# A change to a kernel

A Trainium2 kernel in raw Bass. Each change is traced through the code before it is run; then its result is given, and at the end why.

## The inputs

From the reference program:

~~~python
kernel_name = 'mk_adaln_attn_ffn_d1_seqx_r8_05dfe0'
~~~

The reference program's inputs, by name, type and shape:

~~~text
x: float32 [32, 128, 128]
cond_512: float32 [32, 64]
L0_cond_weight: float32 [128, 128]
L0_cond_bias: float32 [128]
L0_cond_affine_w: float32 [128, 64]
L0_cond_affine_b: float32 [128]
L0_attn_W_in: float32 [128, 128]
L0_attn_b_in: float32 [128]
L0_attn_W_out: float32 [128, 128]
L0_attn_b_out: float32 [128]
L0_attn_decay: float32 []
L0_attn_mix: float32 []
L0_cond2_k_aff_w: float32 [128, 64]
L0_cond2_k_aff_b: float32 [128]
L0_cond2_k_w: float32 [128, 128]
L0_cond2_k_b: float32 [128]
L0_cond2_o_aff_w: float32 [128, 64]
L0_cond2_o_aff_b: float32 [128]
L0_cond2_o_w: float32 [128, 128]
L0_cond2_o_b: float32 [128]
L0_ffn_gate_w: float32 [128, 8]
L0_ffn_w1: float32 [8, 128, 512]
L0_ffn_b1: float32 [8, 512]
L0_ffn_w2: float32 [8, 512, 128]
L0_ffn_b2: float32 [8, 128]
~~~

## The kernel

This version passes the check below. Parts that the changes do not touch are left out, as marked.

~~~python
from contextlib import ExitStack
import concourse.bass as bass
from concourse import mybir
F32 = mybir.dt.float32
U32 = mybir.dt.uint32
ALU = mybir.AluOpType
ACT = mybir.ActivationFunctionType
AX = mybir.AxisListType.X
P = 128
CLAMP = 256.0
EPS = 1e-8
def adaln_attn_ffn(
    nc, x, cond, cw, c_bias, c_affw, c_affb, w_in, b_in, w_out, b_out, decay, mix,
    k_affw, k_affb, k_w, k_b, o_affw, o_affb, o_w, o_b, gate_w, w1, b1, w2, b2, out,
):
    B, L, C = x.shape
    WD = cond.shape[1]
    NE, _, F = w1.shape
    H, D = 16, C // 16
    assert L == P and C == P and D == 8
    G = 4
    GT = G * L
    NG = B // G
    NO = H // 2 + 1
    WRAP = H // 2
    UW = WRAP + H
    NLO = 3
    KQ = 4
    NCH = H // KQ
    FK = F // P
    T = B * L
    CAP = T + P
    NS = (T + NE * (P - 1)) // P
    RW = 2 * C + 2
    CZ, CX, CWT, CID = 0, C, 2 * C, 2 * C + 1
    SKIP = 2 * T
    xg = x.rearrange("(g k) t c -> g t k c", k=G)
    out_rows = out.rearrange("b t c -> (b t) c")
    rows_dram = nc.dram_tensor("expert_rows", (NE * CAP + P, RW), F32, kind="Internal").ap()
    with ExitStack() as ctx:
        def sb(name, shape, dt=F32):
            return ctx.enter_context(nc.sbuf_tensor(name, shape, dt))
        def sem(name):
            return ctx.enter_context(nc.semaphore(name))
        bank = [ctx.enter_context(nc.psum_tensor(f"bank{i}", [P, 512], F32)) for i in range(6)]
        ps_e = ctx.enter_context(nc.psum_tensor("ps_e", [P, H, G, H], F32))
        ps_a, ps_b, ps_av, ps_c, ps_d, ps_l = bank
        ps_h, ps_hT = bank[0:3], bank[3:6]
        pair = ps_e[:, :, :, :].rearrange("p o k h -> p (o k h)")
# ... lines 50 to 61 left out
        affs = sb("affs", [P, 3, WD])
        affsT = sb("affsT", [WD, 3, P])
        condt = sb("condt", [B, WD])
        condT = sb("condT", [WD, B])
        vec = sb("vec", [P, 8])
        scal = sb("scal", [P, 4])
        decayt = sb("decayt", [P, L])
        mods = sb("mods", [P, 3, 2, B])
        styles, demod = mods[:, :, 0, :], mods[:, :, 1, :]
        mod_a = [sb(f"mod_a{p}", [P, 2, 2, G]) for p in range(2)]
        mod_c = [sb(f"mod_c{p}", [P, 2, G]) for p in range(2)]
        styles2 = sb("styles2", [P, 3, B])
# ... lines 74 to 82 left out
        b2s = sb("b2s", [P, NE, C])
        x_in = [sb(f"x_in{p}", [P, G, C]) for p in range(2)]
        xT = sb("xT", [P, GT])
        xm = sb("xm", [P, GT])
        yaff = sb("yaff", [P, GT])
        ypad = sb("ypad", [P, G, L + 1])
        ymix = sb("ymix", [P, GT])
# ... lines 90 to 98 left out
        U = sb("U", [P, NO, G, UW])
# ... lines 100 to 150 left out
        s_sty_ps = sem("sty_ps")
        s_sty_sb = sem("sty_sb")
        s_sq_sb = sem("sq_sb")
        s_dem_ps = sem("dem_ps")
# ... lines 155 to 157 left out
        s_setup_done = sem("setup_done")
        s_xT_ps = sem("xT_ps")
        s_xT_sb = sem("xT_sb")
        s_xm_sb = sem("xm_sb")
        s_y_ps = sem("y_ps")
        s_y_aff = sem("y_aff")
        s_y_clip = sem("y_clip")
        s_y_mix = sem("y_mix")
# ... lines 166 to 169 left out
        s_o_ps = sem("o_ps")
        s_x2_sb = sem("x2_sb")
        s_x2t_ps = sem("x2t_ps")
        s_x2tok_sb = sem("x2tok_sb")
        s_x2s_sb = sem("x2s_sb")
# ... lines 175 to 180 left out
        s_ulo_sb = sem("ulo_sb")
        s_mod_a = sem("mod_a")
        s_mod_c = sem("mod_c")
        s_e3_sb = sem("e3_sb")
# ... lines 185 to 236 left out
        s_oid_sb = sem("oid_sb")
        x_ld = [sem(f"x_ld{p}") for p in range(2)]
        scat = [sem(f"scat{p}") for p in range(2)]
        z_ld = [sem(f"z_ld{u}") for u in range(3)]
        rest_ld = [sem(f"rest_ld{u}") for u in range(3)]
        o_out = [sem(f"o_out{u}") for u in range(3)]
        def due(n):
            return not isinstance(n, int) or n > 0
        def tiles(ap):
            return ap.rearrange("p (k t) -> p k t", k=G)
        def per_batch(table):
            return table.unsqueeze(2).to_broadcast([P, G, L])
        def table_entry(kind, i, engine, most):
            return nc.values_load(tab[0:1, kind, bass.ds(i, 1)], engines=(engine,), min_val=0, max_val=most,
                                  skip_runtime_bounds_check_because="the table was cut off at its largest entries")
        def tail_of(ex, engine):
            return nc.values_load(tail_row[0:1, ex:ex + 1], engines=(engine,), min_val=ex * CAP, max_val=ex * CAP + T,
                                  skip_runtime_bounds_check_because="an expert has no more rows than there are tokens")
        def run_steps(eng, step):
            step(0, 0, True, True, False, False, False)
            step(1, 1, True, True, True, False, False)
            step(2, 0, True, True, True, True, False)
            with eng.Fori(0, (NG - 4) // 2) as i:
                step(i * 2 + 3, 1, True, True, True, True, True)
                step(i * 2 + 4, 0, True, True, True, True, True)
            step(NG - 1, 1, False, True, True, True, True)
            step(NG, 0, False, False, True, True, True)
            step(NG + 1, 1, False, False, False, True, True)
            step(NG + 2, 0, False, False, False, False, True)
        block = ctx.enter_context(nc.Block())
        @block.sync
        def _(sp):
            for j, w in enumerate((cw, w_in, w_out, k_w, o_w)):
                sp.dma_start(mats[:, j, :], w).then_inc(s_mats_ld, 16)
            for j, v in enumerate((c_affb, k_affb, o_affb, c_bias, b_in, b_out, k_b, o_b)):
                sp.dma_start(vec[:, j:j + 1], v.rearrange("(p a) -> p a", a=1)).then_inc(s_vec_ld, 16)
            sp.dma_start(x_in[1][:, :, :], xg[1]).then_inc(x_ld[1], 16)
            sp.dma_start(gatew[:, :], gate_w).then_inc(s_gate_ld, 16)
            sp.wait_ge(s_vec_ld, 128)
            sp.wait_ge(s_scal_ld, 32)
            sp.wait_ge(x_ld[1], 16)
            sp.dma_start(w1s[:, :, :], w1.rearrange("e c f -> c e f")).then_inc(s_exp_ld, 16)
            sp.dma_start(w2s[:, :, :, :], w2.rearrange("e (k p) c -> p e k c", p=P)).then_inc(s_exp_ld, 16)
            sp.dma_start(b1s[:, :, :], b1.rearrange("(a e) f -> a e f", a=1).to_broadcast([P, NE, F])).then_inc(s_exp_ld, 16)
            sp.dma_start(b2s[:, :, :], b2.rearrange("(a e) f -> a e f", a=1).to_broadcast([P, NE, C])).then_inc(s_exp_ld, 16)
            with sp.Fori(0, (NG - 2) // 2) as i:
                for p in range(2):
                    sp.wait_ge(s_xT_ps, i * 2 + (1 + p))
                    sp.dma_start(x_in[p][:, :, :], xg[bass.ds(i * 2 + (2 + p), 1)].rearrange("a t k c -> (a t) k c")).then_inc(x_ld[p], 16)
            sp.wait_ge(s_consts, 1)
            sp.dma_start(rows_dram[NE * CAP:NE * CAP + P, :], tail[:, :]).then_inc(s_zero_done, 16)
            sp.wait_ge(s_tail_row, 1)
            for ex in range(0, NE, 2):
                r = tail_of(ex, mybir.EngineType.SP)
                sp.dma_start(rows_dram[bass.ds(r, P), :], tail[:, :]).then_inc(s_tails_done, 16)
            sp.wait_ge(s_tab_sb, 1)
            sp.wait_ge(s_zero_done, 16)
            sp.wait_ge(s_tails_done, 16 * NE)
            for p in range(2):
                sp.wait_ge(scat[p], 16 * G * (NG // 2))
            def load_z(q, u, first=False):
                i = q * 3 + u
                r = table_entry(1, i, mybir.EngineType.SP, NE * CAP)
                if not first:
                    sp.wait_ge(s_zt2_ps, i - 2)
                sp.dma_start(zin[u][:, :], rows_dram[bass.ds(r, P), CZ:CZ + C]).then_inc(z_ld[u], 16)
            def load_rest(q, u, first=False):
                i = q * 3 + u
                r = table_entry(1, i, mybir.EngineType.SP, NE * CAP)
                if not first:
                    sp.wait_ge(s_orow_sb, i - 2)
                sp.dma_start(rest[u][:, :], rows_dram[bass.ds(r, P), CX:RW]).then_inc(rest_ld[u], 16)
            for u in range(3):
                load_z(0, u, True)
            for u in range(3):
                load_rest(0, u, True)
            load_z(1, 0)
            load_z(1, 1)
            with sp.Fori(1, NS // 3 - 1) as q:
                for u in range(3):
                    load_z(*((q, 2) if u == 0 else (q + 1, u - 1)))
                    load_rest(q, u)
            q = NS // 3 - 1
            load_z(q, 2)
            for u in range(3):
                load_rest(q, u)
        @block.gpsimd
        def _(gp):
            gp.memset(tail[:, :], 0.0).then_inc(s_selz, 1)
            gp.memset(ident[:, :], 0.0).then_inc(s_selz, 1)
            gp.memset(ones[:, :], 1.0).then_inc(s_selz, 1)
            gp.wait_ge(s_selz, 3)
            gp.memset(tail[:, CID:CID + 1], float(SKIP))
            gp.affine_select(out=ident[:, :], in_=ident[:, :], compare_op=ALU.not_equal, fill=1.0, base=0,
                             pattern=[[-1, P]], channel_multiplier=1)
            gp.affine_select(out=lower[:, :], in_=ones[:, :], compare_op=ALU.is_gt, fill=0.0, base=0,
                             pattern=[[1, P]], channel_multiplier=-1)
            gp.iota(iota_e[:, :, :], pattern=[[0, G], [1, NE]], base=0, channel_multiplier=0, allow_small_or_imprecise_dtypes=True)
            gp.iota(ecap[:, :], pattern=[[CAP, NE]], base=0, channel_multiplier=0, allow_small_or_imprecise_dtypes=True)
            gp.iota(iota_k[:, :, :], pattern=[[0, NE], [P, B]], base=0, channel_multiplier=0, allow_small_or_imprecise_dtypes=True)
            gp.iota(iota_i[:, :, :], pattern=[[1, NS], [0, NE]], base=0, channel_multiplier=0, allow_small_or_imprecise_dtypes=True)
            gp.memset(ypad[:, :, 0:1], 0.0)
            gp.memset(onehot[:, G:G + 1, :], 0.0)
            gp.iota(tokid[:, :], pattern=[[L, B]], base=0, channel_multiplier=1, allow_small_or_imprecise_dtypes=True)
            gp.drain().then_inc(s_consts, 1)
            gp.sem_inc(s_rows_free, 2)
            gp.wait_ge(s_consts, 1)
            gp.wait_ge(s_setup_done, 1)
            def products(dst, o0, o1, kx):
                n = o1 - o0
                q = bass.AP(tensor=kx, offset=0, ap=[[G * 2 * C, P], [0, n], [2 * C, G], [1, C]])
                qo = bass.AP(tensor=kx, offset=o0 * D, ap=[[G * 2 * C, P], [D, n], [2 * C, G], [1, C]])
                return gp.tensor_tensor(dst, q, qo, ALU.mult)
            def modulations(g, u):
                gp.tensor_copy(mod_a[u][:, :, :, :], mods[:, 0:2, :, bass.ds(g * G, G)]).then_inc(s_mod_a, 1)
            modulations(0, 0)
            def step(s, u, do_h, do_a, do_b, do_c, do_d):
                ga, gb, gc, gd = s, s - 1, s - 2, s - 3
                if do_h:
                    modulations(s + 1, 1 - u)
                if do_c:
                    gp.tensor_copy(mod_c[u][:, :, :], mods[:, 2, :, bass.ds(gc * G, G)]).then_inc(s_mod_c, 1)
                if do_a:
                    gp.wait_ge(s_x2_sb, ga + 1)
                    gp.tensor_tensor(tiles(x2s[:, :]), tiles(x2T[:, :]), per_batch(mod_a[u][:, 1, 0, :]), ALU.mult).then_inc(s_x2s_sb, 1)
                if do_b:
                    c = NCH - 1
                    kx = kext[1 - u]
                    gp.wait_ge(s_e3_sb, gb + 1)
                    if due(gb * NCH - 1):
                        gp.wait_ge(s_av_ps, gb * NCH - 1)
                    ec = e3[:, :, :, :].rearrange("p o k h -> p (o k h)").unsqueeze(2).to_broadcast([P, KQ * G * H, D])
                    vo = bass.AP(tensor=kx, offset=c * KQ * D, ap=[[G * 2 * C, P], [D, KQ], [2 * C, G], [1, C]])
                    gp.tensor_tensor(av[c][:, :, :].rearrange("p o (kh d) -> p (o kh) d", d=D), ec, vo, ALU.mult).then_inc(s_av3_prod, 1)
                    gp.wait_ge(s_av3_prod, gb + 1)
                    gp.tensor_tensor(av[c][:, 0:KQ // 2, :], av[c][:, 0:KQ // 2, :], av[c][:, KQ // 2:KQ, :], ALU.add).then_inc(s_av3_sb, 1)
                if do_a:
                    gp.wait_ge(s_kext_sb, ga + 1)
                    if due(ga):
                        gp.wait_ge(s_u_sb, ga)
                    products(qk[:, NLO:NO, :, :], NLO, NO, kext[u]).then_inc(s_qkhi_sb, 1)
                if do_d:
                    gp.wait_ge(s_x2_rows, gd + 1)
                    gp.wait_ge(s_z_rows, gd + 1)
                    gp.wait_ge(s_pos_sb, gd + 1)
                    gp.nop(nofuse=True)
                    for k in range(G):
                        gp.indirect_dma_start(rows_dram[:, :], bass.IndirectOffsetOnAxis(ap=pos[1 - u][:, k:k + 1], axis=0),
                                              rows[1 - u][:, k, :], None).then_inc(scat[1 - u], 16)
                    gp.wait_ge(scat[1 - u], (gd + u + 1) * (8 * G))
                    gp.nop(nofuse=True)
                    gp.sem_inc(s_rows_free, 1)
            run_steps(gp, step)
            def send(i, u, n):
                gp.wait_ge(s_orow_sb, i + 1)
                gp.wait_ge(s_oid_sb, i + 1)
                gp.nop(nofuse=True)
                gp.indirect_dma_start(out_rows, bass.IndirectOffsetOnAxis(ap=oid[u][:, 0:1], axis=0), orow[u], None,
                                      bounds_check=T - 1, oob_is_err=False).then_inc(o_out[u], 16)
            with gp.Fori(0, NS // 3) as i:
                for u in range(3):
                    send(i * 3 + u, u, i)
            for u in range(3):
                gp.wait_ge(o_out[u], 16 * (NS // 3))
        @block.tensor
        def _(pe):
            mm = nc.tensor.matmul
            def transpose4(dst, src):
                for k in range(G):
                    last = nc.tensor.transpose(dst[:, k * P:(k + 1) * P], src(k), ident[:, :])
                return last
            pe.wait_ge(s_consts, 1)
            pe.wait_ge(s_mats_ld, 80)
            transpose4(ps_a, lambda k: mats[:, k, :])
            nc.tensor.transpose(ps_b[:, 0:P], mats[:, 4, :], ident[:, :]).then_inc(s_setT_ps, 1)
            pe.wait_ge(s_aff_ld, 64)
            for j in range(3):
                nc.tensor.transpose(ps_av[0:WD, j * P:(j + 1) * P], affs[:, j, :], ident[:, :])
            nc.tensor.transpose(ps_c[0:WD, 0:B], condt[:, :], ident[0:B, 0:B]).then_inc(s_aux_ps, 1)
            pe.wait_ge(s_aux_sb, 1)
            for j in range(3):
                last = mm(ps_d[:, j * B:(j + 1) * B], affsT[:, j, :], condT[:, :], start=True, stop=True)
            last.then_inc(s_sty_ps, 1)
            pe.wait_ge(s_sq_sb, 1)
            for j in range(3):
                last = mm(ps_l[:, j * B:(j + 1) * B], sqT[:, j, :], styles2[:, j, :], start=True, stop=True)
            last.then_inc(s_dem_ps, 1)
            pe.wait_ge(s_gate_ld, 16)
            def value_sums(g, c, offsets=range(KQ)):
                if c == NCH - 1:
                    pe.wait_ge(s_av3_sb, g + 1)
                else:
                    pe.wait_ge(s_av_sb, g * (NCH - 1) + (c + 1))
                if c == 0 and due(g):
                    pe.wait_ge(s_att_sb, g)
                if c == NCH - 1:
                    offsets = [o for o in offsets if o < KQ // 2]
                for o in offsets:
                    last = mm(ps_av[:, :], ident[:, :], av[c][:, o, :], start=c == 0 and o == 0, stop=c == NCH - 2 and o == KQ - 1)
                if o == (KQ // 2 if c == NCH - 1 else KQ) - 1:
                    last.then_inc(s_av_ps, 1)
            def head_turn(g, u):
                pe.wait_ge(x_ld[u], (g - u) * 8 + 16)
                transpose4(ps_d, lambda k: x_in[u][:, k, :]).then_inc(s_xT_ps, 1)
            def head_product(g):
                pe.wait_ge(s_xm_sb, g + 1)
                mm(ps_b[:, :], matsT[:, 0, :], xm[:, :], start=True, stop=True).then_inc(s_y_ps, 1)
            def head_hidden(g):
                pe.wait_ge(s_inp_sb, g + 1)
                if due(g):
                    pe.wait_ge(s_kext_sb, g)
                mm(ps_a[:, :], matsT[:, 1, :], inp[:, :], start=True, stop=True).then_inc(s_h_ps, 1)
            head_turn(0, 0)
            head_product(0)
            head_hidden(0)
            def step(s, u, do_h, do_a, do_b, do_c, do_d):
                ga, gb, gc, gd = s, s - 1, s - 2, s - 3
                if do_c:
                    value_sums(gc, 2, range(0, 1))
                if do_a:
                    pe.wait_ge(s_st_sb, ga + 1)
                    mm(ps_b[:, :], matsT[:, 2, :], stT[:, :], start=True, stop=True).then_inc(s_o_ps, 1)
                if do_c:
                    value_sums(gc, 2, range(1, KQ // 2))
                if do_a:
                    pe.wait_ge(s_x2_sb, ga + 1)
                    transpose4(ps_a, lambda k: x2T[:, k * P:(k + 1) * P]).then_inc(s_x2t_ps, 1)
                if do_h:
                    head_turn(s + 1, 1 - u)
                if do_a:
                    pe.wait_ge(s_x2s_sb, ga + 1)
                    mm(ps_b[:, :], matsT[:, 3, :], x2s[:, :], start=True, stop=True).then_inc(s_kx_ps, 1)
                if do_c:
                    value_sums(gc, 2, range(KQ // 2, KQ))
                if do_a:
                    pe.wait_ge(s_kxT_sb, ga + 1)
                    transpose4(ps_a, lambda k: kxT[:, k * P:(k + 1) * P]).then_inc(s_kt_ps, 1)
                if do_d:
                    pe.wait_ge(s_oh_sb, gd + 1)
                    oh = onehot[:, :, :].rearrange("p k e -> p (k e)")
                    mm(ps_l[:, 64:64 + (G + 1) * NE], lower[:, :], oh, start=True, stop=False)
                    for k in range(1, G + 1):
                        last = mm(ps_l[:, 64 + k * NE:64 + (G + 1) * NE], ones[:, :], oh[:, 0:(G + 1 - k) * NE], start=False, stop=k == G)
                    last.then_inc(s_rank_ps, 1)
                if do_h:
                    head_product(s + 1)
                if do_c:
                    pe.wait_ge(s_att_sb, gc + 1)
                    if due(gc):
                        pe.wait_ge(s_z_rows, gc)
                    transpose4(ps_c, lambda k: att[:, k * P:(k + 1) * P]).then_inc(s_at_ps, 1)
                if do_b:
                    value_sums(gb, 0)
                if do_c:
                    pe.wait_ge(s_attT_sb, gc + 1)
                    mm(ps_d[:, :], matsT[:, 4, :], attT[:, :], start=True, stop=True).then_inc(s_z_ps, 1)
                if do_b:
                    value_sums(gb, 1)
                if do_c:
                    pe.wait_ge(s_zT_sb, gc + 1)
                    if due(gc):
                        pe.wait_ge(s_base_sb, gc + 1)
                    for k in range(G):
                        last = mm(ps_l[:, k * NE:(k + 1) * NE], zT[:, k * P:(k + 1) * P], gatew[:, :], start=True, stop=True)
                    last.then_inc(s_lg_ps, 1)
                    transpose4(ps_c, lambda k: zT[:, k * P:(k + 1) * P]).then_inc(s_zt_ps, 1)
                if do_b:
                    value_sums(gb, 3, range(0, 1))
                if do_h:
                    head_hidden(s + 1)
                if do_b:
                    value_sums(gb, 3, range(1, KQ // 2))
            run_steps(pe, step)
            pe.wait_ge(s_tab_sb, 1)
            pe.wait_ge(s_exp_ld, 64)
            def z_transpose(q, u):
                pe.wait_ge(z_ld[u], q * 16 + 16)
                nc.tensor.transpose(ps_z, zin[u][:, :], ident[:, :]).then_inc(s_zt2_ps, 1)
            def up(q, u, r):
                i = q * 3 + u
                pe.wait_ge(s_zt2_sb, i + 1)
                if due(i - 2):
                    pe.wait_ge(s_hb_sb, i - 2)
                mm(ps_h[u][:, :], zt[u][:, :], w1s[:, bass.ds(r, 1), :].rearrange("p a f -> p (a f)"),
                   start=True, stop=True).then_inc(s_h2_ps, 1)
            def turn(q, u):
                i = q * 3 + u
                pe.wait_ge(s_hg_sb, i + 1)
                transpose4(ps_hT[u], lambda k: hg[u][:, k * P:(k + 1) * P]).then_inc(s_hgT_ps, 1)
            def down(q, u, r):
                i = q * 3 + u
                pe.wait_ge(s_hgT_sb, i + 1)
                if due(i):
                    pe.wait_ge(s_yb_sb, i)
                for k in range(FK):
                    last = mm(ps_y, hgT[u][:, k * P:(k + 1) * P],
                              w2s[:, bass.ds(r, 1), k, :].rearrange("p a c -> p (a c)"), start=k == 0, stop=k == FK - 1)
                last.then_inc(s_y2_ps, 1)
            def expert(q, u):
                return table_entry(0, q * 3 + u, mybir.EngineType.PE, NE - 1)
            def back(q, u, n):
                return (q, u - n) if u >= n else (q - 1, u - n + 3)
            def tile_steps(q, feed=3):
                r_up = expert(q, 0)
                for u in range(3):
                    up(q, u, r_up)
                    r_down = expert(*back(q, u, 2))
                    if u < feed:
                        z_transpose(*back(q + 1, u, 2))
                    turn(*back(q, u, 1))
                    if u < 2:
                        r_up = expert(q, u + 1)
                    down(*back(q, u, 2), r_down)
            z_transpose(0, 0)
            up(0, 0, expert(0, 0))
            z_transpose(0, 1)
            up(0, 1, expert(0, 1))
            z_transpose(0, 2)
            turn(0, 0)
            up(0, 2, expert(0, 2))
            z_transpose(1, 0)
            turn(0, 1)
            down(0, 0, expert(0, 0))
            with pe.Fori(1, NS // 3 - 1) as q:
                tile_steps(q)
            q = NS // 3 - 1
            tile_steps(q, feed=2)
            turn(q, 2)
            down(q, 1, expert(q, 1))
            down(q, 2, expert(q, 2))
        @block.scalar
        def _(act):
            a = nc.scalar.activation
            for j, v in enumerate((c_affw, k_affw, o_affw)):
                act.dma_start(affs[:, j, :], v).then_inc(s_aff_ld, 16)
            act.dma_start(condt[:, :], cond).then_inc(s_aff_ld, 16)
            for j, v in enumerate((decay, mix)):
                act.dma_start(scal[:, j:j + 1], v.rearrange("(p a) -> p a", a=1).to_broadcast([P, 1])).then_inc(s_scal_ld, 16)
            act.dma_start(x_in[0][:, :, :], xg[0]).then_inc(x_ld[0], 16)
            act.preload_act_table(ACT.Sqrt)
            act.wait_ge(s_setT_ps, 1)
            a(matsT[:, 0:4, :].rearrange("p j c -> p (j c)"), ps_a[:, :], ACT.Copy)
            a(matsT[:, 4, :], ps_b[:, 0:P], ACT.Copy).then_inc(s_setT_sb, 1)
            act.wait_ge(s_aux_ps, 1)
            a(condT[:, :], ps_c[0:WD, 0:B], ACT.Copy)
            a(affsT[:, :, :].rearrange("p j c -> p (j c)"), ps_av[0:WD, 0:3 * P], ACT.Copy).then_inc(s_aux_sb, 1)
            act.wait_ge(s_sty_ps, 1)
            act.wait_ge(s_vec_ld, 128)
            for j, gain in enumerate((float(WD) ** -0.5, 1.0, 1.0)):
                last = a(styles[:, j, :], ps_d[:, j * B:(j + 1) * B], ACT.Identity, bias=vec[:, j:j + 1], scale=gain)
            last.then_inc(s_sty_sb, 1)
            act.wait_ge(s_var_sb, 1)
            a(root[:, :, :], var[:, :, :], ACT.Sqrt).then_inc(s_root_sb, 1)
            def affine4(dst, src, scales, bias):
                for k in range(G):
                    last = a(dst[:, k * P:(k + 1) * P], src[:, k * P:(k + 1) * P], ACT.Identity,
                             scale=scales[:, k:k + 1], bias=bias)
                return last
            act.preload_act_table(ACT.Exp)
            act.wait_ge(s_setup_done, 1)
            def head_copies(g, u):
                act.wait_ge(s_mod_a, g + 1)
                act.wait_ge(s_xT_ps, g + 1)
                affine4(xm, ps_d, mod_a[u][:, 0, 0, :], 0.0).then_inc(s_xm_sb, 1)
                if due(g):
                    act.wait_ge(s_x2_sb, g)
                a(xT[:, :], ps_d[:, :], ACT.Copy).then_inc(s_xT_sb, 1)
            def head_demod(g, u):
                act.wait_ge(s_y_ps, g + 1)
                affine4(yaff, ps_b, mod_a[u][:, 0, 1, :], vec[:, 3:4]).then_inc(s_y_aff, 1)
            head_copies(0, 0)
            head_demod(0, 0)
            def step(s, u, do_h, do_a, do_b, do_c, do_d):
                ga, gb, gc, gd = s, s - 1, s - 2, s - 3
                if do_a:
                    act.wait_ge(s_y_clip, ga + 1)
                    a(tiles(ymix[:, :]), ypad[:, :, 1:L + 1], ACT.Copy, scale=scal[:, 1:2]).then_inc(s_y_mix, 1)
                    act.wait_ge(s_h_ps, ga + 1)
                    a(hT[:, :], ps_a[:, :], ACT.Relu, bias=vec[:, 4:5]).then_inc(s_h_sb, 1)
                if do_d:
                    act.wait_ge(s_zt_ps, gd + 1)
                    a(rows[1 - u][:, :, CZ:CZ + C], tiles(ps_c[:, :]), ACT.Copy).then_inc(s_z_rows, 1)
                if do_b:
                    act.wait_ge(s_sclo_sb, gb + 1)
                    a(ps_e[:, 0:H // 2, :, :], sc[:, 0:H // 2, :, :], ACT.Exp, scale=float(D) ** -0.5).then_inc(s_elo_sb, 1)
                    act.wait_ge(s_sc_sb, gb + 1)
                    a(ps_e[:, H // 2:H, :, :], sc[:, H // 2:H, :, :], ACT.Exp, scale=float(D) ** -0.5).then_inc(s_e_sb, 1)
                    a(e3[:, :, :, :], sc[:, H - KQ:H, :, :], ACT.Exp, scale=float(D) ** -0.5).then_inc(s_e3_sb, 1)
                if do_a:
                    act.wait_ge(s_x2t_ps, ga + 1)
                    a(x2tok[:, bass.ds(ga * G, G), :], tiles(ps_a[:, :]), ACT.Copy).then_inc(s_x2tok_sb, 1)
                if do_a:
                    act.wait_ge(s_kx_ps, ga + 1)
                    affine4(kxT, ps_b, mod_a[u][:, 1, 1, :], vec[:, 6:7]).then_inc(s_kxT_sb, 1)
                if do_d:
                    act.wait_ge(s_ld_sb, gd + 1)
                    a(le[:, :, :], ld[:, :, :], ACT.Exp).then_inc(s_le_sb, 1)
                if do_h:
                    head_copies(s + 1, 1 - u)
                if do_a:
                    act.wait_ge(s_kt_ps, ga + 1)
                    for r in range(2):
                        last = a(kext[u][:, :, r * C:(r + 1) * C], tiles(ps_a[:, :]), ACT.Copy)
                    last.then_inc(s_kext_sb, 1)
                if do_h:
                    head_demod(s + 1, 1 - u)
                if do_c:
                    act.wait_ge(s_mod_c, gc + 1)
                    act.wait_ge(s_at_ps, gc + 1)
                    affine4(attT, ps_c, mod_c[u][:, 0, :], 0.0).then_inc(s_attT_sb, 1)
                    act.wait_ge(s_rows_free, gc + 1)
                    a(rows[u][:, :, CX:CX + C], x2tok[:, bass.ds(gc * G, G), :], ACT.Copy)
                    a(rows[u][:, :, CID:CID + 1], tokid[:, bass.ds(gc * G, G)].unsqueeze(2), ACT.Copy).then_inc(s_x2_rows, 1)
                    act.wait_ge(s_z_ps, gc + 1)
                    affine4(zT, ps_d, mod_c[u][:, 1, :], vec[:, 7:8]).then_inc(s_zT_sb, 1)
            run_steps(act, step)
            def z_copy(q, u):
                act.wait_ge(s_zt2_ps, q * 3 + (u + 1))
                a(zt[u][:, :], ps_z, ACT.Copy).then_inc(s_zt2_sb, 1)
            def gelu(q, u):
                act.wait_ge(s_hb_sb, q * 3 + (u + 1))
                a(hg[u], hb[u], ACT.Gelu).then_inc(s_hg_sb, 1)
            def turned(q, u):
                act.wait_ge(s_hgT_ps, q * 3 + (u + 1))
                a(hgT[u], ps_hT[u][:, :], ACT.Copy).then_inc(s_hgT_sb, 1)
            act.preload_act_table(ACT.Gelu)
            act.wait_ge(s_tail_row, 1)
            for ex in range(1, NE, 2):
                r = tail_of(ex, mybir.EngineType.Activation)
                act.dma_start(rows_dram[bass.ds(r, P), :], tail[:, :]).then_inc(s_tails_done, 16)
            z_copy(0, 0)
            z_copy(0, 1)
            gelu(0, 0)
            z_copy(0, 2)
            turned(0, 0)
            gelu(0, 1)
            z_copy(1, 0)
            turned(0, 1)
            gelu(0, 2)
            with act.Fori(1, NS // 3 - 1) as q:
                for u in range(3):
                    z_copy(*((q, u + 1) if u < 2 else (q + 1, 0)))
                    turned(*((q, u - 1) if u else (q - 1, 2)))
                    gelu(q, u)
            q = NS // 3 - 1
            for u in range(3):
                if u < 2:
                    z_copy(q, u + 1)
                turned(*((q, u - 1) if u else (q - 1, 2)))
                gelu(q, u)
            turned(q, 2)
        @block.vector
        def _(dve):
            v = nc.vector
            tt, ts = v.tensor_tensor, v.tensor_scalar
            chain = [0]
            def then(ins):
                chain[0] += 1
                ins.then_inc(s_dchain, 1)
                dve.wait_ge(s_dchain, chain[0])
            dve.wait_ge(s_consts, 1)
            v.tensor_copy(base[:, :], ecap[:, :]).then_inc(s_base_sb, 1)
            dve.wait_ge(s_scal_ld, 32)
            then(ts(decayt[:, :], ones[:, :], scal[:, 0:1], None, ALU.mult))
            then(ts(scal[:, 2:3], scal[:, 1:2], -1.0, 1.0, ALU.mult, ALU.add))
            dve.wait_ge(s_setT_sb, 1)
            dve.wait_ge(s_sty_sb, 1)
            tt(styles2[:, :, :], styles, styles, ALU.mult)
            tt(sqT[:, 0, :], matsT[:, 0, :], matsT[:, 0, :], ALU.mult)
            tt(sqT[:, 1:3, :], matsT[:, 3:5, :], matsT[:, 3:5, :], ALU.mult).then_inc(s_sq_sb, 1)
            dve.wait_ge(s_dem_ps, 1)
            ts(var[:, :, :].rearrange("p j b -> p (j b)"), ps_l[:, 0:3 * B], EPS, None, ALU.add).then_inc(s_var_sb, 1)
            dve.wait_ge(s_root_sb, 1)
            then(v.reciprocal(inv[:, :, :], root[:, :, :]))
            then(tt(newt[:, :, :], inv[:, :, :], inv[:, :, :], ALU.mult))
            then(tt(newt[:, :, :], newt[:, :, :], var[:, :, :], ALU.mult))
            then(ts(newt[:, :, :], newt[:, :, :], -0.5, 1.5, ALU.mult, ALU.add))
            tt(demod, inv[:, :, :], newt[:, :, :], ALU.mult).then_inc(s_setup_done, 1)
            def shifted(o1):
                return bass.AP(tensor=U, offset=o1 * G * UW + WRAP - o1,
                               ap=[[NO * G * UW, P], [G * UW - 1, H - NO], [UW, G], [1, H]])
            def heads(ap):
                return ap.rearrange("p (k h) -> p k h", k=G)
            def step(s, u, do_h, do_a, do_b, do_c, do_d):
                ga, gb, gc, gd = s, s - 1, s - 2, s - 3
                kx = kext[1 - u]
                def value_products(c):
                    back = (3, 2, 0)[c]
                    if due(gb * NCH - back):
                        dve.wait_ge(s_av_ps, gb * NCH - back)
                    ec = ps_e[:, c * KQ:(c + 1) * KQ, :, :].rearrange("p o k h -> p (o k h)").unsqueeze(2).to_broadcast([P, KQ * G * H, D])
                    vo = bass.AP(tensor=kx, offset=c * KQ * D, ap=[[G * 2 * C, P], [D, KQ], [2 * C, G], [1, C]])
                    tt(av[c][:, :, :].rearrange("p o (kh d) -> p (o kh) d", d=D), ec, vo, ALU.mult).then_inc(s_av_sb, 1)
                if do_b:
                    dve.wait_ge(s_kext_sb, gb + 1)
                    q = bass.AP(tensor=kx, offset=0, ap=[[G * 2 * C, P], [0, NLO], [2 * C, G], [1, C]])
                    qo = bass.AP(tensor=kx, offset=0, ap=[[G * 2 * C, P], [D, NLO], [2 * C, G], [1, C]])
                    tt(qk[:, 0:NLO, :, :], q, qo, ALU.mult).then_inc(s_qk_sb, 1)
                if do_a:
                    dve.wait_ge(s_y_aff, ga + 1)
                    ts(ypad[:, :, 1:L + 1], tiles(yaff[:, :]), CLAMP, -CLAMP, ALU.min, ALU.max).then_inc(s_y_clip, 1)
                if do_b:
                    dve.wait_ge(s_qk_sb, gb + 1)
                    v.reduce_sum(U[:, 0:NLO, :, WRAP:UW], qk[:, 0:NLO, :, :].rearrange("p o k (h d) -> p (o k) h d", d=D), AX).then_inc(s_ulo_sb, 1)
                if do_a:
                    dve.wait_ge(s_y_mix, ga + 1)
                    v.scalar_tensor_tensor(tiles(inp[:, :]), ypad[:, :, 0:L], scal[:, 2:3], tiles(ymix[:, :]),
                                           ALU.mult, ALU.add).then_inc(s_inp_sb, 1)
# ... lines 745 to 751 left out
                if do_a:
                    dve.wait_ge(s_h_sb, ga + 1)
                    for k in range(G):
                        last = v.tensor_tensor_scan(stT[:, k * L:(k + 1) * L], decayt[:, :], hT[:, k * L:(k + 1) * L], 0.0,
                                                    ALU.mult, ALU.add)
                    last.then_inc(s_st_sb, 1)
                if do_d:
                    dve.wait_ge(s_lmax_sb, gd + 1)
# ... lines 760 to 773 left out
                if do_a:
                    dve.wait_ge(s_o_ps, ga + 1)
                    v.scalar_tensor_tensor(x2T[:, :], ps_b[:, :], vec[:, 5:6], xT[:, :], ALU.add, ALU.add).then_inc(s_x2_sb, 1)
                if do_b:
                    dve.wait_ge(s_m_part, gb + 1)
# ... lines 779 to 782 left out
                if do_b:
                    dve.wait_ge(s_m_sb, gb + 1)
                    if due(gb):
                        dve.wait_ge(s_e3_sb, gb)
                    m = heads(mx[:, 2, :]).unsqueeze(1)
# ... lines 788 to 844 left out
            def bias_up(q, u):
                i = q * 3 + u
                r = table_entry(0, i, mybir.EngineType.DVE, NE - 1)
                dve.wait_ge(s_h2_ps, i + 1)
                if due(i - 2):
                    dve.wait_ge(s_hg_sb, i - 2)
                tt(hb[u], ps_h[u][:, :], b1s[:, bass.ds(r, 1), :].rearrange("p a f -> p (a f)"), ALU.add).then_inc(s_hb_sb, 1)
            def finish(q, u, first):
                i = q * 3 + u
                r = table_entry(0, i, mybir.EngineType.DVE, NE - 1)
                dve.wait_ge(s_y2_ps, i + 1)
                tt(yb[u], ps_y, b2s[:, bass.ds(r, 1), :].rearrange("p a f -> p (a f)"), ALU.add).then_inc(s_yb_sb, 1)
                if not first:
                    dve.wait_ge(o_out[u], q * 16)
                dve.wait_ge(rest_ld[u], q * 16 + 16)
                v.tensor_copy(oid[u][:, :], rest[u][:, CID - C:CID - C + 1]).then_inc(s_oid_sb, 1)
                dve.wait_ge(s_yb_sb, i + 1)
                v.scalar_tensor_tensor(orow[u], yb[u], rest[u][:, CWT - C:CWT - C + 1], rest[u][:, 0:C],
                                       ALU.mult, ALU.add).then_inc(s_orow_sb, 1)
            for u in range(3):
                bias_up(0, u)
            finish(0, 0, True)
            def tile_step(q, u, first=False):
                bias_up(q, u)
                finish(*((q, 0) if u == 2 else (q - 1, u + 1)), first)
            for u in range(3):
                tile_step(1, u, u < 2)
# ... lines 872 to 877 left out
_INS = ['x', 'cond_512', 'L0_cond_weight', 'L0_cond_bias', 'L0_cond_affine_w', 'L0_cond_affine_b', 'L0_attn_W_in',
# ... lines 879 to 881 left out
def kernel(**inputs):
# ... lines 883 to 887 left out
    for name in _INS:
# ... lines 889 to 891 left out
        args.append(nc.dram_tensor(f"in_{name}_dram", a.shape, mybir.dt.from_np(a.dtype), kind="ExternalInput").ap())
    shape = tuple(inputs['x'].shape)
    args.append(nc.dram_tensor("out_0_dram", shape, mybir.dt.float32, kind="ExternalOutput").ap())
    adaln_attn_ffn(nc, *args)
    r = run_bass_kernel_spmd(nc, [arrays], core_ids=[0])
    return r.results[0]["out_0_dram"]
~~~

## The check

Each version is built for the chip and then run in the instruction-level simulator with its race detector on. The run must end, and the outputs must be finite and agree with the reference within bounds. A version can fail by a data race, a semaphore race, a deadlock, NaN or inf, wrong values, a read of memory that it has not written, or a refusal by the build. The simulator fills memory that was never written with NaN and refuses most reads of bytes that still belong to an earlier tile. The race detector takes semaphore waits and drains, with what follows from them, as order. Queue order serves between TensorE's matmuls and transposes, except in the row-tile case below; on another engine it does not order a compute instruction's write after an earlier compute instruction's read, whatever the distance. It also counts as data races, when nothing orders them, two engines on one PSUM bank and 32-partition quadrant, reads included; two matmuls from different row tiles of one tiling mode into one bank and quadrant; and two Pool instructions in which different Q7 cores both read or both write the same 16 partitions, the cores being counted from each operand's start partition. A wait on an engine's compute instruction covers its earlier compute instructions. Most reads of SBUF or PSUM bytes last written under another tensor's name are refused, padding included.

## Change 1, to the kernel above

~~~diff
--- before.py
+++ after.py
@@ -357,6 +357,7 @@
                 if do_c:
                     gp.tensor_copy(mod_c[u][:, :, :], mods[:, 2, :, bass.ds(gc * G, G)]).then_inc(s_mod_c, 1)
                 if do_a:
+                    gp.wait_ge(s_mod_a, ga + 1)
                     gp.wait_ge(s_x2_sb, ga + 1)
                     gp.tensor_tensor(tiles(x2s[:, :]), tiles(x2T[:, :]), per_batch(mod_a[u][:, 1, 0, :]), ALU.mult).then_inc(s_x2s_sb, 1)
                 if do_b:
@@ -413,9 +414,11 @@
             for j in range(3):
                 nc.tensor.transpose(ps_av[0:WD, j * P:(j + 1) * P], affs[:, j, :], ident[:, :])
             nc.tensor.transpose(ps_c[0:WD, 0:B], condt[:, :], ident[0:B, 0:B]).then_inc(s_aux_ps, 1)
+            pe.wait_ge(x_ld[0], 16)
+            transpose4(ps_d, lambda k: x_in[0][:, k, :]).then_inc(s_xT_ps, 1)
             pe.wait_ge(s_aux_sb, 1)
             for j in range(3):
-                last = mm(ps_d[:, j * B:(j + 1) * B], affsT[:, j, :], condT[:, :], start=True, stop=True)
+                last = mm(ps_c[:, P + j * B:P + (j + 1) * B], affsT[:, j, :], condT[:, :], start=True, stop=True)
             last.then_inc(s_sty_ps, 1)
             pe.wait_ge(s_sq_sb, 1)
             for j in range(3):
@@ -446,7 +449,6 @@
                 if due(g):
                     pe.wait_ge(s_kext_sb, g)
                 mm(ps_a[:, :], matsT[:, 1, :], inp[:, :], start=True, stop=True).then_inc(s_h_ps, 1)
-            head_turn(0, 0)
             head_product(0)
             head_hidden(0)
             def step(s, u, do_h, do_a, do_b, do_c, do_d):
@@ -537,16 +539,16 @@
             def back(q, u, n):
                 return (q, u - n) if u >= n else (q - 1, u - n + 3)
             def tile_steps(q, feed=3):
-                r_up = expert(q, 0)
+                first = r_up = expert(q, 0)
                 for u in range(3):
                     up(q, u, r_up)
-                    r_down = expert(*back(q, u, 2))
+                    r_down = expert(*back(q, u, 2)) if u < 2 else first
                     if u < feed:
                         z_transpose(*back(q + 1, u, 2))
                     turn(*back(q, u, 1))
+                    down(*back(q, u, 2), r_down)
                     if u < 2:
                         r_up = expert(q, u + 1)
-                    down(*back(q, u, 2), r_down)
             z_transpose(0, 0)
             up(0, 0, expert(0, 0))
             z_transpose(0, 1)
@@ -574,6 +576,17 @@
                 act.dma_start(scal[:, j:j + 1], v.rearrange("(p a) -> p a", a=1).to_broadcast([P, 1])).then_inc(s_scal_ld, 16)
             act.dma_start(x_in[0][:, :, :], xg[0]).then_inc(x_ld[0], 16)
             act.preload_act_table(ACT.Sqrt)
+            def affine4(dst, src, scales, bias):
+                for k in range(G):
+                    last = a(dst[:, k * P:(k + 1) * P], src[:, k * P:(k + 1) * P], ACT.Identity,
+                             scale=scales[:, k:k + 1], bias=bias)
+                return last
+            def head_copies(g, scales):
+                act.wait_ge(s_xT_ps, g + 1)
+                affine4(xm, ps_d, scales, 0.0).then_inc(s_xm_sb, 1)
+                if due(g):
+                    act.wait_ge(s_x2_sb, g)
+                a(xT[:, :], ps_d[:, :], ACT.Copy).then_inc(s_xT_sb, 1)
             act.wait_ge(s_setT_ps, 1)
             a(matsT[:, 0:4, :].rearrange("p j c -> p (j c)"), ps_a[:, :], ACT.Copy)
             a(matsT[:, 4, :], ps_b[:, 0:P], ACT.Copy).then_inc(s_setT_sb, 1)
@@ -583,29 +596,18 @@
             act.wait_ge(s_sty_ps, 1)
             act.wait_ge(s_vec_ld, 128)
             for j, gain in enumerate((float(WD) ** -0.5, 1.0, 1.0)):
-                last = a(styles[:, j, :], ps_d[:, j * B:(j + 1) * B], ACT.Identity, bias=vec[:, j:j + 1], scale=gain)
+                last = a(styles[:, j, :], ps_c[:, P + j * B:P + (j + 1) * B], ACT.Identity, bias=vec[:, j:j + 1], scale=gain)
             last.then_inc(s_sty_sb, 1)
+            act.wait_ge(s_sty_sb, 1)
+            head_copies(0, styles[:, 0, 0:G])
             act.wait_ge(s_var_sb, 1)
             a(root[:, :, :], var[:, :, :], ACT.Sqrt).then_inc(s_root_sb, 1)
-            def affine4(dst, src, scales, bias):
-                for k in range(G):
-                    last = a(dst[:, k * P:(k + 1) * P], src[:, k * P:(k + 1) * P], ACT.Identity,
-                             scale=scales[:, k:k + 1], bias=bias)
-                return last
             act.preload_act_table(ACT.Exp)
             act.wait_ge(s_setup_done, 1)
-            def head_copies(g, u):
-                act.wait_ge(s_mod_a, g + 1)
-                act.wait_ge(s_xT_ps, g + 1)
-                affine4(xm, ps_d, mod_a[u][:, 0, 0, :], 0.0).then_inc(s_xm_sb, 1)
-                if due(g):
-                    act.wait_ge(s_x2_sb, g)
-                a(xT[:, :], ps_d[:, :], ACT.Copy).then_inc(s_xT_sb, 1)
-            def head_demod(g, u):
+            def head_demod(g, scales):
                 act.wait_ge(s_y_ps, g + 1)
-                affine4(yaff, ps_b, mod_a[u][:, 0, 1, :], vec[:, 3:4]).then_inc(s_y_aff, 1)
-            head_copies(0, 0)
-            head_demod(0, 0)
+                affine4(yaff, ps_b, scales, vec[:, 3:4]).then_inc(s_y_aff, 1)
+            head_demod(0, demod[:, 0, 0:G])
             def step(s, u, do_h, do_a, do_b, do_c, do_d):
                 ga, gb, gc, gd = s, s - 1, s - 2, s - 3
                 if do_a:
@@ -632,14 +634,15 @@
                     act.wait_ge(s_ld_sb, gd + 1)
                     a(le[:, :, :], ld[:, :, :], ACT.Exp).then_inc(s_le_sb, 1)
                 if do_h:
-                    head_copies(s + 1, 1 - u)
+                    act.wait_ge(s_mod_a, s + 2)
+                    head_copies(s + 1, mod_a[1 - u][:, 0, 0, :])
                 if do_a:
                     act.wait_ge(s_kt_ps, ga + 1)
                     for r in range(2):
                         last = a(kext[u][:, :, r * C:(r + 1) * C], tiles(ps_a[:, :]), ACT.Copy)
                     last.then_inc(s_kext_sb, 1)
                 if do_h:
-                    head_demod(s + 1, 1 - u)
+                    head_demod(s + 1, mod_a[1 - u][:, 0, 1, :])
                 if do_c:
                     act.wait_ge(s_mod_c, gc + 1)
                     act.wait_ge(s_at_ps, gc + 1)
~~~

### Trace

1. Hunks, in the diff's order.
- Pool `step`: new `gp.wait_ge(s_mod_a, ga + 1)` before the `x2s` multiply.
- PE setup: `x_in[0]` is transposed into `ps_d` ahead of `s_aux_sb`, incrementing `s_xT_ps`. The style products move from `ps_d` to `ps_c` columns `P + j*B` onwards.
- PE: `head_turn(0, 0)` removed.
- PE `tile_steps`: `first` is kept for u=2, and `down` precedes the next `r_up` load.
- ACT: `affine4` and `head_copies` are defined earlier, taking `scales`. Styles are read from `ps_c`. New `act.wait_ge(s_sty_sb, 1)` and `head_copies(0, styles[:, 0, 0:G])` come before the root.
- ACT: `head_demod(0, demod[:, 0, 0:G])` reads `mods` directly. The `s_mod_a` wait leaves `head_copies` and stands in `step` as `s + 2`.

2. Pool wait. At step 0 Pool has issued `modulations(0, 0)` and `modulations(1, 1)`, so the count reaches 2 and the wait wants 1. At step 1 the count reaches 3 and the wait wants 2. For a loop trip s=3, four earlier groups plus group 4 give 5 and the wait wants 4. At s=NG-1 `do_h` is false, the count is NG and the wait wants NG. All increments come from Pool, already issued, so no cycle arises. The wait covers the copy into `mod_a[u]`.

3. Early transpose, supply. `x_in[0]` is loaded by `act.dma_start(x_in[0]...)`, issued before ACT waits on anything. PE waits for `x_ld[0]` at 16, the full count of one DMA. Can a second load raise `x_ld[0]` ambiguously? SP reloads `x_in[0]` only after `sp.wait_ge(s_xT_ps, i * 2 + 1)`, which is 1 at i=0, hence after this transpose. `head_turn(2, 0)` then wants (2-0)*8+16 = 32, which matches. `ident` is ready by `pe.wait_ge(s_consts, 1)`.

4. The `s_xT_ps` count. The removed `head_turn(0, 0)` gave the first increment and the new transpose gives it instead. `head_turn(1, 1)` gives the second. SP's waits of 1 and 2 and ACT's `g + 1` keep their meaning.

5. `ps_d`. Its former setup users have moved away, so the transpose is the first writer, filling 4*128 = 512 columns. ACT reads it for `xm` and `xT` after `s_xT_ps >= 1`. The next PE write is `head_turn(1, 1)`, after `pe.wait_ge(s_x2_sb, 1)`. Does that cover ACT's `xT` read? `x2` waits for `s_o_ps`, behind `s_st_sb`, `s_h_sb` and the ACT Relu. That Relu follows the `xT` copy in ACT's stream, and a wait on it covers earlier compute instructions. No bank conflict.

6. `ps_c`. The transpose of `condt` writes columns 0:B. The products write P to P+3B. The transpose output and condition layout need B ≤ 128, so the top is at most 128+384 = 512, inside the bank, and disjoint from 0:B. ACT reads `ps_c[0:WD, 0:B]` before the `affsT` copy that increments `s_aux_sb`; PE waits for `s_aux_sb` before the products. ACT's style reads wait for `s_sty_ps`. Each product is a lone `start=True, stop=True` group. A later start clears written-bits and not data, as the Trainium skill's PSUM page says, so styles j=0 and j=1 survive. The next PE write to `ps_c` is the `att` transpose, far behind `s_att_sb` and thus the whole setup.

7. ACT's early copies. `styles` is written by ACT and then used as a scale operand. An unordered read of a fresh scale could be stale, but `act.wait_ge(s_sty_sb, 1)` stands between, and the last of the three writes carries the increment. Values: `mod_a[0][:, 0, 0, :]` was a copy of `mods[:, 0, 0, 0:4]`, and `styles[:, 0, 0:G]` is that slice. Each `scales[:, k:k+1]` is [P, 1]. The Sqrt table is active, while Identity and Copy are already used under it in this setup, and the Trainium skill's ScalarE page lists copy and identity in every set.

8. Can the early ACT waits lock? ACT needs `s_xT_ps` at 1. PE issues that before waiting on `s_aux_sb`, and it needs only `x_ld[0]`, `s_consts`, `s_mats_ld` and `s_aff_ld`. ACT's earlier setup waits need PE transposes and products only. The root then waits for `s_var_sb`, fed by `s_dem_ps` and `s_sq_sb`, neither behind ACT's copies. No cycle.

9. `head_product(0)` may now run before `s_setup_done`. It reads `matsT[:, 0, :]`, written by ACT before `xm`, and `xm` by `s_xm_sb >= 1`. It writes `ps_b`, whose only earlier reader is ACT's `matsT[:, 4, :]` copy, also earlier than `xm`. DVE's setup reads `ps_l`, another bank. ACT still reads `ps_d` for `xT`, a different bank again.

10. `head_demod(0)`. `demod[:, 0, 0:G]` is `mods[:, 0, 1, 0:4]`, the former content of `mod_a[0][:, 0, 1, :]`. DVE's last setup multiply writes it with `s_setup_done`, and ACT waits for that first. The `styles` bytes are not altered by any printed DVE setup line. The setup declarations at lines 74 to 82 are left out; nothing printed shows them sharing bytes with `xm` or `xT`.

11. The removed ACT wait for group 0. Who orders ACT's step-0 read of `mod_a[0][:, 1, 1, :]` for `kxT`? ACT waits for `s_kx_ps >= 1`; PE's product waited for `s_x2s_sb >= 1`; Pool's multiply comes after `gp.wait_ge(s_mod_a, 1)`. The new Pool wait closes this chain, and also Pool's own read of `mod_a[0][:, 1, 0, :]`, which formerly leaned on ACT's wait through `s_x2_sb`. For group 1 onward ACT waits `s + 2` at the previous step: 2 for group 1 at s=0, 5 for group 4 at s=3, NG for the last group at NG-2.

12. Overwrites of `mod_a`. At step 1 Pool writes `mod_a[0]`. At step 0 it waited for `s_kext_sb >= 1`, which ACT increments after the `kxT` reads of `mod_a[0]`. At step 2 `mod_a[1]` follows `s_kext_sb >= 2`, after ACT's head reads at step 0 and `kxT` at step 1. Ordered. Pool's own multiply is behind the same chain through `s_x2s_sb`.

13. `tile_steps`. `back(q, u, 2)` gives (q-1, 1), (q-1, 2), (q, 0) for u = 0, 1, 2. `first` is entry q*3+0, exactly the third. u=0 and u=1 still load their own value. `r_up` for u+1 is loaded after `down` and before the next `up`. The matmul order stays `up`, `z_transpose`, `turn`, `down`, so all counts hold; in the last call `feed=2` only skips a transpose. One register value lives longer, and one load fewer is made. `r_up` is rebound in Python and does not rewrite `first`, since each `values_load` gives a separate value. At q=1 and q=NS//3-1 the mapping is the same.

14. Names. `a` is defined above `affine4`, and `demod` and `styles` come from the outer function. The later `head_copies` calls pass `mod_a[1 - u][:, 0, 0, :]`, the same slice as before.

15. Weighing. No printed line leads to a fault. The riskiest new access is the step-0 reading of `mod_a[0]` after ACT dropped its first wait; `gp.wait_ge(s_mod_a, ga + 1)` with the `s_x2s_sb` and `s_kx_ps` chain closes it. The reuse of `ps_c` is closed by `pe.wait_ge(s_aux_sb, 1)`. Small doubt remains over unseen declarations and the longer-lived register. The forecast is a pass.

Verdict before the run: it passes the check (chance of passing: 90 in 100).

### Result

The version passed the check.

## Why change 1 passed

A near version failed with a data race:

~~~text
RaceCondition: Single-core race (core 0)
READ(mod_a0) without proper synchronization with prior op WRITE(mod_a0) which is Pool instruction #19, but this READ is only synchronized with Pool instructions through #18.
Prior Instruction I-388 :  PL TensorCopy wait:S[setup_done]>=1 out=[dt.float32@mod_a0_set:[[16, 128], [1, 16]]] in=[dt.float32@mods_set:[[192, 128], [32, 4], [1, 4]]]  update:S[mod_a]++1
Current Instruction I-391 :  PL TensorTensor wait:S[x2_sb]>=1 out=[dt.float32@x2s_set:[[512, 128], [1, 512]]] in=[dt.float32@x2T_set:[[512, 128], [1, 512]], dt.float32@mod_a0_set+8:[[16, 128], [1, 4], [0, 128]]] op=AluOpType.mult  update:S[x2s_sb]++1
~~~

From that version to this one:

~~~diff
--- before.py
+++ after.py
@@ -358,4 +358,5 @@
                     gp.tensor_copy(mod_c[u][:, :, :], mods[:, 2, :, bass.ds(gc * G, G)]).then_inc(s_mod_c, 1)
                 if do_a:
+                    gp.wait_ge(s_mod_a, ga + 1)
                     gp.wait_ge(s_x2_sb, ga + 1)
                     gp.tensor_tensor(tiles(x2s[:, :]), tiles(x2T[:, :]), per_batch(mod_a[u][:, 1, 0, :]), ALU.mult).then_inc(s_x2s_sb, 1)
~~~

Group 0 used to reach ACT through `mod_a[0]`: `head_copies(0, 0)` did `act.wait_ge(s_mod_a, g + 1)`. Everything up to `s_x2_sb` followed from that wait, so Pool's first `x2s` multiply was ordered behind Pool's own copy into `mod_a[0]` by way of ACT, PE and DVE.

The change makes ACT read `styles[:, 0, 0:G]` and `demod[:, 0, 0:G]` directly. The chain to `s_x2_sb >= 1` then no longer contains a wait on that copy. The added `gp.wait_ge(s_mod_a, ga + 1)` restores the order. ACT's `kxT` read of `mod_a[0]` does not need it: that read follows the multiply through `s_x2s_sb` and `s_kx_ps`, and a wait on an engine's compute instruction covers its earlier compute instructions, the copy included.

The near version lacks only this line. Its message names the pair: copy I-388, Pool instruction #19, writes `mod_a0`. I-391 reads `mod_a0_set+8` with only `S[x2_sb]>=1`, synchronized through #18.

The deciding rule comes from the check and the message: Pool's queue order does not make a written result safe to read, and a wait or drain must. The GPSIMD page describes the hazard between different cores. Here both operands start at partition 0, so each core reads its own partitions. Harm on a chip from the near version is unclear and not run.

The trace in hindsight. The forecast was right. Steps 2, 11 and 12 decided it: step 11 noticed that the multiply "formerly leaned on ACT's wait through `s_x2_sb`" and named the added Pool wait as what replaces it, which the near version's message confirms. Recounted, the `s_mod_a` values hold: 2 against 1 at step 0, 3 against 2 at step 1, 5 against 4 at s=3, NG against NG at the end.

Two steps overstate, without changing the forecast. Step 11 says that the Pool wait closes the chain to ACT's `kxT` read, but `s_x2s_sb` covers Pool's earlier copy without it; only Pool's own read needed the line. Step 8 says that ACT's earlier setup waits need PE transposes and products only, but `act.wait_ge(s_vec_ld, 128)` needs SP's loads, which SP issues before any wait.

Step 13 assumed that each `values_load` keeps its own value, and step 10 rested on declarations left out. The pass settles both doubts for the simulator, including the register that lives longer. It settles neither for a chip.

To carry over. When a consumer on another engine stops reading a buffer and its wait goes, check which same-engine reads of that buffer were ordered only through that wait, Pool's reads of its own copies included.
